# A change to a kernel

A Trainium2 kernel in raw Bass. Each change is traced through the code before it is run; then its result is given, and at the end why.

## The inputs

From the reference program:

~~~python
kernel_name = 'mk_xattn_seq_d1_seqx_r4_64a91f'
~~~

The reference program's inputs, by name, type and shape:

~~~text
x: float32 [16, 112, 320]
ctx_2048: float32 [16, 375, 512]
fside_S_0: float32 [112]
L0_xattn_W_q: float32 [320, 320]
L0_xattn_W_k: float32 [512, 320]
L0_xattn_W_v: float32 [512, 320]
L0_xattn_W_k_ip: float32 [512, 320]
L0_xattn_W_v_ip: float32 [512, 320]
L0_xattn_W_out: float32 [320, 320]
L0_xattn_b_out: float32 [320]
~~~

## The kernel

This version passes the check below. Parts that the changes do not touch are left out, as marked.

~~~python
import concourse.bass as bass
from concourse import mybir
from concourse.alu_op_type import AluOpType as ALU
from contextlib import ExitStack
F32 = mybir.dt.float32
F16 = mybir.dt.float16
ACT = mybir.ActivationFunctionType
AX = mybir.AxisListType
B, S, C = 16, 112, 320
T, E = 375, 512
NIP = 4
TX = T - NIP
H = 20
DH = C // H
P = 128
EC = E // P
CC = (C + P - 1) // P
CR = C - (CC - 1) * P
TC = T // 3
NT = 3
TROWS = [min(TC, TX - i * TC) for i in range(NT)]
NG = C // 32
HH = H // 2
VW = DH + 1 + NIP
OW = HH * 2 * VW
HALF_W = OW + HH * NIP
EPS = 1e-12
SEM_SCALE = 0.5
W_UP = 64.0
G_DOWN = 1.0 / 64.0
Q_SCALE = DH ** -0.5
NM = 11
PIECES_K, PIECE_Q, PIECES_G, PIECE_GT, PIECES_V = (0, 1, 2), 3, (4, 5, 6), 7, (8, 9, 10)
MAKE_STEP = {0: 0, 2: 1, 4: 2, 6: 3, 8: 4, 10: 5, 12: 6, 13: 7, 14: 8, 16: 9, 18: 10}
NX = 4
PIECES_TEXT, PIECE_X = (0, 1, 2), 3
TURN_STEP = {1: 0, 3: 1, 5: 2, 7: 3}
NF = 4
FINISH_STEP = {9: 0, 11: 1, 15: 2, 17: 3}
VALS_STEP, NORM_STEP = 0, 1
POW_STEPS = (2, 3, 4, 5)
ARG_STEP, EXP_STEP, PROB_STEP = 6, 7, 8
TEXT_OUT_STEP = 8
K_IP_STEP, RESIDUAL_STEP = 1, 19
POW_HEADS = H // len(POW_STEPS)
SP_ = P
TP = 3 * P
FINAL_CHAIN = 11
SETUP_CHAIN = 3
def channels(j):
    return P if j < CC - 1 else CR
class Batch:
    def __init__(self, n, odd, pair):
        self.n, self.odd, self.pair = n, odd, pair
    def next(self):
        return Batch(self.n + 1, 1 - self.odd, self.pair + self.odd)
    def last(self):
        return Batch(self.n - 1, 1 - self.odd, self.pair - (1 - self.odd))
def build(nc, x, ctx, mask, w_q, w_k, w_v, w_k_ip, w_v_ip, w_out, b_out, out):
    scratch = nc.dram_tensor("v_ip_scratch", (B * NIP, C), F32, kind="Internal").ap()
    stack = ExitStack()
    with stack:
        def sb(name, shape, dt=F32):
            return stack.enter_context(nc.sbuf_tensor(name, shape, dt))
        def ps(name, shape):
            return stack.enter_context(nc.psum_tensor(name, shape, F32))
        def sem(name):
            return stack.enter_context(nc.semaphore(name))
# ... lines 69 to 72 left out
        q_mask = sb("q_mask", [P, 2])
        mask_sb = sb("mask_sb", [S, 1])
        bias_sb = sb("bias_sb", [S, C])
        wq_sb = sb("wq_sb", [P, CC, CC * P])
        wo_sb = sb("wo_sb", [P, CC, C])
        w_raw = sb("w_raw", [P, EC, 4, C])
        w_hi = sb("w_hi", [P, EC, 2, C], F16)
        w_lo = sb("w_lo", [P, EC, 2, C], F16)
        ip_rows = sb("ip_rows", [B * NIP, E])
# ... lines 82 to 93 left out
        x_bias = [sb(f"x_bias{i}", [S, C]) for i in range(2)]
        text_hi = [sb(f"text_hi{i}", [P, EC, TP], F16) for i in range(2)]
        text_lo = [sb(f"text_lo{i}", [P, EC, TP], F16) for i in range(2)]
        x_T = sb("x_T", [P, CC, S])
        k_hi = sb("k_hi", [P, CC, T], F16)
        k_lo = sb("k_lo", [P, CC, T], F16)
        q_hi = sb("q_hi", [P, CC, 2, SP_], F16)
# ... lines 101 to 114 left out
        quad = [sb(f"quad{i}", [S, H]) for i in range(2)]
        half_sb = [sb(f"half_sb{i}", [S, 2, HALF_W]) for i in range(2)]
        vals = sb("vals", [S, H, VW])
        rsum = sb("rsum", [S, H])
        nrm = sb("nrm", [S, 4, H])
        fused = sb("fused", [S, H, NIP])
        fmax = sb("fmax", [S, 3, H])
        fexp = sb("fexp", [S, H, NIP])
        fprob = sb("fprob", [S, H, NIP])
        fprob_T = sb("fprob_T", [H * NIP, S])
        text_out = sb("text_out", [S, C])
        attn = sb("attn", [S, CC * P])
        attn_T = sb("attn_T", [P, CC, S])
        out_sb = sb("out_sb", [S, C])
        ps_score = [ps(f"ps_score{i}", [P, 512]) for i in range(2)]
        ps_pT = ps("ps_pT", [P, 512])
# ... lines 131 to 133 left out
        ps_light = ps("ps_light", [P, 512])
        s_w = [sem(f"s_w{i}") for i in range(4)]
        s_wq, s_wo, s_ip = sem("s_wq"), sem("s_wo"), sem("s_ip")
# ... lines 137 to 143 left out
        s_zero, s_const, s_qmask, s_wsplit_hi, s_wsplit_lo = (sem(n) for n in ("s_zero", "s_const", "s_qmask", "s_wsplit_hi", "s_wsplit_lo"))
        s_pool_set, s_fill, s_ipsq, s_ipdiag = sem("s_pool_set"), sem("s_fill"), sem("s_ipsq"), sem("s_ipdiag")
        s_setup_pe, s_setup_ev = sem("s_setup_pe"), sem("s_setup_ev")
        s_prep, s_prep_hi, s_prep_lo = sem("s_prep"), sem("s_prep_hi"), sem("s_prep_lo")
# ... lines 148 to 150 left out
        s_pT, s_pT_hi, s_pT_lo = sem("s_pT"), sem("s_pT_hi"), sem("s_pT_lo")
        s_prob_16, s_dual = sem("s_prob_16"), sem("s_dual")
        s_gram, s_val, s_quad, s_half = sem("s_gram"), sem("s_val"), sem("s_quad"), sem("s_half")
        s_vals, s_chain, s_n2, s_rn, s_rsum = sem("s_vals"), sem("s_chain"), sem("s_n2"), sem("s_rn"), sem("s_rsum")
        s_fin_arg, s_fin_exp, s_fprob = sem("s_fin_arg"), sem("s_fin_exp"), sem("s_fprob")
        s_text_out, s_fin, s_fin_ev = sem("s_text_out"), sem("s_fin"), sem("s_fin_ev")
        SETUP_BANKS = (ps_prep, ps_gram[0], ps_gram[1])
        TURN_BANKS = (*ps_score, ps_pT, ps_light)
        block = stack.enter_context(nc.Block())
        def reached(eng, s, value):
            if not (isinstance(value, int) and value <= 0):
                eng.wait_ge(s, value)
        def all_batches(eng, body, tail):
            pairs = B // 2
            body(Batch(0, 0, 0), True, True, False)
            body(Batch(1, 1, 0), True, True, True)
            with eng.Fori(1, pairs - 1) as i:
                body(Batch(2 * i, 0, i), True, True, True)
                body(Batch(2 * i + 1, 1, i), True, True, True)
            body(Batch(B - 2, 0, pairs - 1), True, False, True)
            body(Batch(B - 1, 1, pairs - 1), False, False, True)
            tail(Batch(B, 0, pairs))
# ... lines 173 to 218 left out
            def body(b, prepare, turning, finishing):
                if turning:
                    load_ctx(b.next().next())
                    load_x(b.next().next())
                if isinstance(b.n, int) and b.n == 0:
                    spread_v_ip()
                if prepare:
                    stack_kq(b.next())
            all_batches(sp, body, lambda b: None)
        @block.gpsimd
        def _(pool):
            for x_ in x_sb:
                nc.gpsimd.memset(x_[:, C:CC * P], 0.0)
            nc.gpsimd.memset(wq_sb[:, :, C:CC * P], 0.0).then_inc(s_zero, 1)
            nc.gpsimd.memset(ident[:, :], 0.0)
            nc.gpsimd.memset(head_rows[:, :, :], 1.0).then_inc(s_fill, 1)
            pool.wait_ge(s_fill, 1)
# ... lines 236 to 281 left out
            def end(f, step):
                if step == VALS_STEP:
                    hs = half_sb[f.odd]
                    pool.wait_ge(s_half, 2 * f.n + 2)
                    reached(pool, s_text_out, f.n)
                    reached(pool, s_fin_arg, f.n)
                    for half in range(2):
                        o = hs[:, half, 0:OW].rearrange("s (h w) -> s h w", w=2 * VW)
                        last = nc.gpsimd.tensor_tensor(vals[:, half * HH:(half + 1) * HH, :], o[:, :, 0:VW], o[:, :, VW:2 * VW], ALU.add)
                    last.then_inc(s_vals, 1)
                if step in POW_STEPS:
                    h0 = POW_STEPS.index(step) * POW_HEADS
                    pool.wait_ge(s_n2, f.n + 1)
                    nc.gpsimd.tensor_tensor(nrm[:, 3, h0:h0 + POW_HEADS], nrm[:, 2, h0:h0 + POW_HEADS],
                                            minus_half[0:S, 0:POW_HEADS], ALU.pow).then_inc(s_rn, 1)
                if step == TEXT_OUT_STEP:
# ... lines 298 to 302 left out
            def body(b, prepare, turning, finishing):
                for h in range(H):
                    if h + 1 < H:
                        duals(b, h + 1)
                    elif prepare:
                        duals(b.next(), 0)
                    if finishing:
                        end(b.last(), h)
                    if prepare and h == K_IP_STEP:
                        batch_k_ip(b.next())
                    if prepare and h == RESIDUAL_STEP:
                        residual(b.next())
            def tail(b):
                for step in range(TEXT_OUT_STEP + 1):
                    end(b.last(), step)
            all_batches(pool, body, tail)
        @block.tensor
        def _(pe):
            def split3(dst, parts_l, parts_r, chunks):
                n, total = 0, 3 * chunks
                for c in range(chunks):
                    for a, b_ in ((0, 0), (0, 1), (1, 0)):
                        last = nc.tensor.matmul(dst, parts_l(a, c), parts_r(b_, c), start=(n == 0), stop=(n == total - 1))
                        n += 1
                return last
            w = (w_hi, w_lo)
            def light_bank_free(turned, finished):
                reached(pe, s_turn_lo, turned)
                reached(pe, s_turn_hi, turned)
                reached(pe, s_fin_ev, finished)
# ... lines 333 to 347 left out
            def make(a, k, banks=(ps_prep,)):
# ... lines 349 to 363 left out
                                  lambda h_, e: text[h_][:, e, 0:TX], EC)
                elif k == PIECE_Q:
                    for j in range(CC):
                        for c in range(CC):
                            last = nc.tensor.matmul(bank[:, j * S:(j + 1) * S], wq_sb[0:channels(c), c, j * P:(j + 1) * P],
                                                    x_T[0:channels(c), c, :], start=(c == 0), stop=(c == CC - 1))
                elif k in PIECES_G:
                    i = k - PIECES_G[0]
                    m, n0 = TROWS[i], i * TC
# ... lines 373 to 385 left out
            def scores(b, h):
                g = H * b.n + h
                if h == 0:
                    pe.wait_ge(s_kst[b.odd], 256 * (b.pair + 1))
                    pe.wait_ge(s_qst[b.odd], 256 * (b.pair + 1))
                reached(pe, s_prob, g - 1)
                nc.tensor.matmul(ps_score[h % 2][:, 0:TX], q_st[b.odd][:, h // 2, h % 2, :], k_st[b.odd][:, h // 2, 0:TX],
                                 start=True, stop=True).then_inc(s_score, 1)
# ... lines 394 to 434 left out
                                 k_st[b.odd][:, h // 2, TX:T], start=True, stop=True, skip_group_check=True).then_inc(s_val, 1)
            def finish(f, k):
                if k == 0:
                    pe.wait_ge(s_fprob, f.n + 1)
                    last = nc.tensor.transpose(ps_light[0:H * NIP, 0:S], fprob[:, :, :].rearrange("s h n -> s (h n)"), ident[0:S, 0:S])
                elif k == 1:
                    pe.wait_ge(s_vip_in, 16 * H)
                    last = nc.tensor.matmul(ps_light[0:S, 0:C], fprob_T[:, :], vip_diag[:, f.n, :] if isinstance(f.n, int)
                                            else vip_diag[:, bass.ds(f.n, 1), :].rearrange("p a c -> p (a c)"), start=True, stop=True)
                elif k == 2:
                    for c in range(CC):
                        last = nc.tensor.transpose(ps_light[:, c * S:(c + 1) * S], attn[:, c * P:(c + 1) * P], ident[0:S, 0:S])
                else:
                    pe.wait_ge(s_wo, 32)
                    for c in range(CC):
                        last = nc.tensor.matmul(ps_light[0:S, 0:C], attn_T[0:channels(c), c, :], wo_sb[0:channels(c), c, :],
                                                start=(c == 0), stop=(c == CC - 1))
                last.then_inc(s_fin, 1)
            start, second = Batch(0, 0, 0), Batch(1, 1, 0)
            pe.wait_ge(s_const, 1)
            for k in range(NX):
                turn(start, k, TURN_BANKS)
            pe.wait_ge(s_ip, 16 * NIP)
            for e in range(EC):
                last = nc.tensor.transpose(ps_val[:, e * 64:(e + 1) * 64], ip_rows[:, e * P:(e + 1) * P], ident[0:64, 0:64])
            last.then_inc(s_setup_pe, 1)
            pe.wait_ge(s_wsplit_lo, 1)
            for k in PIECES_K:
                make(start, k, SETUP_BANKS)
            pe.wait_ge(s_wq, 32)
            make(start, PIECE_Q, SETUP_BANKS)
            pe.wait_ge(s_setup_ev, 1)
            pe.wait_ge(s_w[2], 16)
            for j in range(CC):
                for e in range(EC):
                    last = nc.tensor.matmul(ps_light[0:channels(j), j * 64:(j + 1) * 64], w_raw[:, e, 2, j * P:j * P + channels(j)],
                                            ip_T[:, e, :], start=(e == 0), stop=(e == EC - 1))
            last.then_inc(s_setup_pe, 1)
            pe.wait_ge(s_const, 3)
            for k in (*PIECES_G, PIECE_GT):
                make(start, k, SETUP_BANKS)
            pe.wait_ge(s_w[3], 16)
            for e in range(EC):
                last = nc.tensor.matmul(ps_val[0:64, 0:C], ip_T[:, e, :], w_raw[:, e, 3, :], start=(e == 0), stop=(e == EC - 1))
            last.then_inc(s_setup_pe, 1)
            pe.wait_ge(s_ipdiag, 1)
            pe.wait_ge(s_setup_ev, 3)
            nc.tensor.matmul(ps_light[0:S, 0:64], ones[:, :], ip_diag[:, :], start=True, stop=True).then_inc(s_setup_pe, 1)
            pe.wait_ge(s_wsplit_lo, 2)
            for k in PIECES_V:
                make(start, k, SETUP_BANKS)
            pe.wait_ge(s_setup_ev, 5)
            for k in range(NX):
                turn(second, k, TURN_BANKS)
            light_bank_free(2 * NX, 0)
            pe.wait_ge(s_prep_lo, NM)
            scores(start, 0)
            scores(start, 1)
            transposes(start, 0)
            def body(b, prepare, turning, finishing):
                turned, finished = (NX * (b.n + 2) if turning else NX * B), (NF * (b.n - 1) if finishing else 0)
                for h in range(H):
                    if h + 2 < H:
# ... lines 498 to 515 left out
            def tail(b):
                for k in range(NF):
                    light_bank_free(NX * B, NF * (B - 1) + k)
                    finish(b.last(), k)
            all_batches(pe, body, tail)
        @block.scalar
        def _(act):
            def turn_hi(a, k, banks=(ps_light,)):
                bank = banks[k % len(banks)]
                act.wait_ge(s_turn, NX * a.n + k + 1)
                if k in PIECES_TEXT:
                    i = k - PIECES_TEXT[0]
                    last = nc.scalar.activation(text_hi[a.odd][:, :, i * TC:(i + 1) * TC],
                                                bank[:, 0:EC * TC].rearrange("p (e t) -> p e t", t=TC), ACT.Copy)
                else:
                    last = nc.scalar.activation(x_T[:, 0:CC - 1, :].rearrange("p c s -> p (c s)"), bank[:, 0:(CC - 1) * S], ACT.Copy)
                last.then_inc(s_turn_hi, 1)
            def make_hi(a, k, banks=(ps_prep,)):
                bank = banks[k % len(banks)]
# ... lines 535 to 564 left out
            def exps(b, h):
                g = H * b.n + h
                act.wait_ge(s_low, g + 1)
                reached(act, s_dual, g - 3)
                nc.scalar.activation(prob[:, h % 4, 0:TX], ps_score[h % 2][0:S, 0:TX], ACT.Exp, bias=low[:, h % 4:h % 4 + 1],
                                     scale=-1.0).then_inc(s_prob, 1)
# ... lines 571 to 580 left out
            def half_out(b, half):
                act.wait_ge(s_val, H * b.n + (half + 1) * HH)
                if half == 0:
                    reached(act, s_text_out, b.n - 1)
                    reached(act, s_fin_arg, b.n - 1)
                nc.scalar.activation(half_sb[b.odd][:, half, :], ps_val[0:S, 0:HALF_W], ACT.Copy).then_inc(s_half, 1)
            def fin_exp(f):
                act.wait_ge(s_fin_arg, f.n + 1)
                reached(act, s_fprob, f.n)
                nc.scalar.activation(fexp[:, :, :], fused[:, :, :], ACT.Exp).then_inc(s_fin_exp, 1)
            def store(f):
                act.wait_ge(s_fin_ev, NF * (f.n + 1))
                act.dma_start(out[f.n, :, :], out_sb[:, :]).then_inc(s_store, 16)
            w_drams = (w_k, w_v, w_k_ip, w_v_ip)
# ... lines 595 to 597 left out
                    act.wait_ge(s_zero, 1)
                    load_rows(act, wq_sb, w_q, s_wq)
            start = Batch(0, 0, 0)
            def split_weight(i):
                act.wait_ge(s_w[i], 16)
                nc.scalar.activation(w_hi[:, :, i, :], w_raw[:, :, i, :], ACT.Copy, scale=W_UP).then_inc(s_wsplit_hi, 1)
            for k in range(NX):
                turn_hi(start, k, TURN_BANKS)
            split_weight(0)
            act.wait_ge(s_qmask, 1)
            for k in (*PIECES_K, PIECE_Q):
                make_hi(start, k, SETUP_BANKS)
            split_weight(1)
            for k in (*PIECES_G, PIECE_GT, *PIECES_V):
                make_hi(start, k, SETUP_BANKS)
            for k in range(NX):
                turn_hi(Batch(1, 1, 0), k, TURN_BANKS)
            exps(start, 0)
            probs_hi(start, 0)
            exps(start, 1)
            halve(start, 0)
            def body(b, prepare, turning, finishing):
                for h in range(H):
                    if h + 1 < H:
                        probs_hi(b, h + 1)
# ... lines 623 to 637 left out
                        turn_hi(b.next().next(), TURN_STEP[h])
                    if finishing and h == EXP_STEP:
                        fin_exp(b.last())
                    if finishing and h == H - 1:
                        store(b.last())
            def tail(b):
                fin_exp(b.last())
                store(b.last())
                act.wait_ge(s_store, 16 * B)
            all_batches(act, body, tail)
        @block.vector
        def _(dve):
            def low_part(out_, psum, scale, hi):
                return nc.vector.scalar_tensor_tensor(out=out_, in0=psum, scalar=scale, in1=hi, op0=ALU.mult, op1=ALU.subtract)
            def turn_lo(a, k, banks=(ps_light,)):
                bank = banks[k % len(banks)]
                dve.wait_ge(s_turn_hi, NX * a.n + k + 1)
                if k in PIECES_TEXT:
                    i = k - PIECES_TEXT[0]
                    hi, lo = (t[a.odd][:, :, i * TC:(i + 1) * TC] for t in (text_hi, text_lo))
                    last = nc.vector.tensor_tensor(lo, bank[:, 0:EC * TC].rearrange("p (e t) -> p e t", t=TC), hi, ALU.subtract)
                else:
                    last = nc.vector.tensor_copy(x_T[:, CC - 1, :], bank[:, (CC - 1) * S:CC * S])
                last.then_inc(s_turn_lo, 1)
            def make_lo(a, k, banks=(ps_prep,)):
                bank = banks[k % len(banks)]
# ... lines 664 to 696 left out
            def minimum(b, h):
                g = H * b.n + h
                dve.wait_ge(s_score, g + 1)
                reached(dve, s_prob, g - 3)
                nc.vector.tensor_reduce(low[:, h % 4:h % 4 + 1], ps_score[h % 2][0:S, 0:TX], AX.X, ALU.min).then_inc(s_low, 1)
            def probs_lo(b, h):
                g = H * b.n + h
                dve.wait_ge(s_pT_hi, g + 1)
                nc.vector.tensor_tensor(pT_lo[:, h % 2, :, 0:S], ps_pT[0:TC, 0:NT * S].rearrange("p (c s) -> p c s", s=S),
                                        pT_hi[:, h % 2, :, 0:S], ALU.subtract).then_inc(s_pT_lo, 1)
# ... lines 707 to 710 left out
                nc.vector.tensor_tensor_reduce(out=quad_junk[:, h % 2, :], in0=ps_gram[h % 2][0:S, 0:TX], in1=dual[:, h % 2, :], scale=1.0,
                                               scalar=0.0, op0=ALU.mult, op1=ALU.add,
                                               accum_out=quad[b.odd][:, h:h + 1]).then_inc(s_quad, 1)
            def chain(f, k, ins):
                ins.then_inc(s_chain, 1)
                dve.wait_ge(s_chain, FINAL_CHAIN * f.n + SETUP_CHAIN + k + 1)
            def soft(f, part):
                def over_ip(v):
                    return v.unsqueeze(2).to_broadcast([S, H, NIP])
                if part == 0:
                    dve.wait_ge(s_vals, f.n + 1)
                    dve.wait_ge(s_quad, H * (f.n + 1))
                    reached(dve, s_text_out, f.n)
                    chain(f, 0, nc.vector.reciprocal(rsum[:, :], vals[:, :, DH]))
                    chain(f, 1, nc.vector.tensor_tensor(nrm[:, 0, :], quad[f.odd][:, :], rsum[:, :], ALU.mult))
                    chain(f, 2, nc.vector.tensor_tensor(nrm[:, 1, :], nrm[:, 0, :], rsum[:, :], ALU.mult))
                    nc.vector.tensor_scalar(nrm[:, 2, :], nrm[:, 1, :], 2.0 / G_DOWN, EPS * EPS, ALU.mult, ALU.max).then_inc(s_n2, 1)
                elif part == 1:
                    dve.wait_ge(s_rn, len(POW_STEPS) * (f.n + 1))
                    reached(dve, s_fin_exp, f.n)
                    chain(f, 3, nc.vector.tensor_tensor(nrm[:, 0, :], nrm[:, 3, :], rsum[:, :], ALU.mult))
                    chain(f, 4, nc.vector.tensor_tensor(fused[:, :, :], vals[:, :, DH + 1:VW], over_ip(nrm[:, 0, :]), ALU.mult))
                    inv = ip_inv[:, :, bass.ds(f.n, 1)].rearrange("s n b -> s b n").to_broadcast([S, H, NIP])
                    chain(f, 5, nc.vector.tensor_tensor(fused[:, :, :], fused[:, :, :], inv, ALU.mult))
                    ip_score = half_sb[f.odd][:, :, OW:HALF_W].rearrange("s a (h n) -> s a h n", n=NIP)
                    halves = fused[:, :, :].rearrange("s (a h) n -> s a h n", a=2)
                    chain(f, 6, nc.vector.tensor_tensor(halves, halves, ip_score, ALU.subtract))
                    chain(f, 7, nc.vector.tensor_reduce(fmax[:, 0, :], fused[:, :, :], AX.X, ALU.max))
                    nc.vector.tensor_tensor(fused[:, :, :], fused[:, :, :], over_ip(fmax[:, 0, :]), ALU.subtract).then_inc(s_fin_arg, 1)
                else:
                    dve.wait_ge(s_fin_exp, f.n + 1)
                    reached(dve, s_fin, NF * f.n)
                    chain(f, 8, nc.vector.tensor_reduce(fmax[:, 1, :], fexp[:, :, :], AX.X, ALU.add))
                    chain(f, 9, nc.vector.reciprocal(fmax[:, 2, :], fmax[:, 1, :]))
                    chain(f, 10, nc.vector.tensor_scalar(fmax[:, 1, :], fmax[:, 2, :], mask_sb[:, 0:1], None, ALU.mult))
                    nc.vector.tensor_tensor(fprob[:, :, :], fexp[:, :, :], over_ip(fmax[:, 1, :]), ALU.mult).then_inc(s_fprob, 1)
            def finish(f, k):
                dve.wait_ge(s_fin, NF * f.n + k + 1)
                if k == 0:
                    last = nc.vector.tensor_copy(fprob_T[:, :], ps_light[0:H * NIP, 0:S])
                elif k == 1:
                    dve.wait_ge(s_text_out, f.n + 1)
                    last = nc.vector.tensor_tensor(attn[:, 0:C], ps_light[0:S, 0:C], text_out[:, :], ALU.add)
                elif k == 2:
                    last = nc.vector.tensor_copy(attn_T[:, :, :].rearrange("p c s -> p (c s)"), ps_light[:, 0:CC * S])
                else:
                    reached(dve, s_store, 16 * f.n)
                    last = nc.vector.tensor_tensor(out_sb[:, :], ps_light[0:S, 0:C], x_bias[f.odd][:, :], ALU.add)
                last.then_inc(s_fin_ev, 1)
            start = Batch(0, 0, 0)
            dve.wait_ge(s_const, 2)
            nc.vector.tensor_reduce(q_mask[:, :], head_rows[:, :, :], AX.X, ALU.add).then_inc(s_chain, 1)
            dve.wait_ge(s_chain, 1)
            nc.vector.tensor_scalar(q_mask[:, :], q_mask[:, :], -Q_SCALE, None, ALU.mult).then_inc(s_qmask, 1)
            for k in range(NX):
                turn_lo(start, k, TURN_BANKS)
            dve.wait_ge(s_setup_pe, 1)
            nc.vector.tensor_copy(ip_T[:, :, :].rearrange("p e t -> p (e t)"), ps_val[:, 0:EC * 64]).then_inc(s_setup_ev, 1)
            dve.wait_ge(s_wsplit_hi, 1)
            low_part(w_lo[:, :, 0, :], w_raw[:, :, 0, :], W_UP, w_hi[:, :, 0, :]).then_inc(s_wsplit_lo, 1)
            dve.wait_ge(s_ip, 16 * NIP)
            nc.vector.tensor_tensor_reduce(out=ip_sq[:, :], in0=ip_rows[:, :], in1=ip_rows[:, :], scale=1.0, scalar=0.0,
                                           op0=ALU.mult, op1=ALU.add, accum_out=ip_norm[:, 0:1]).then_inc(s_chain, 1)
            dve.wait_ge(s_chain, 2)
            nc.vector.tensor_scalar(ip_norm[:, 1:2], ip_norm[:, 0:1], EPS * EPS, None, ALU.max).then_inc(s_ipsq, 1)
            for k in (*PIECES_K, PIECE_Q):
                make_lo(start, k, SETUP_BANKS)
            dve.wait_ge(s_setup_pe, 2)
            dve.wait_ge(s_const, 3)
            for m, c0, c1 in ((P, 0, CC - 1), (CR, CC - 1, CC)):
# ... lines 781 to 792 left out
            nc.vector.tensor_scalar(ip_diag[:, :], ident[0:64, 0:64], ip_norm[:, 3:4], None, ALU.mult).then_inc(s_ipdiag, 1)
            dve.wait_ge(s_setup_pe, 3)
            nc.vector.tensor_copy(vip_rows[:, :], ps_val[0:64, 0:C]).then_inc(s_setup_ev, 1)
            dve.wait_ge(s_wsplit_hi, 2)
            low_part(w_lo[:, :, 1, :], w_raw[:, :, 1, :], W_UP, w_hi[:, :, 1, :]).then_inc(s_wsplit_lo, 1)
            dve.wait_ge(s_setup_pe, 4)
            nc.vector.tensor_copy(ip_inv[:, :, :].rearrange("s n b -> s (n b)"), ps_light[0:S, 0:64]).then_inc(s_setup_ev, 1)
            for k in PIECES_V:
                make_lo(start, k, SETUP_BANKS)
            for k in range(NX):
                turn_lo(Batch(1, 1, 0), k, TURN_BANKS)
            dve.wait_ge(s_small, 32)
            minimum(start, 0)
            minimum(start, 1)
            probs_lo(start, 0)
            def body(b, prepare, turning, finishing):
                for h in range(H):
                    if h + 2 < H:
                        minimum(b, h + 2)
                    elif prepare:
                        minimum(b.next(), h + 2 - H)
                    if prepare and h - 1 in MAKE_STEP:
                        make_lo(b.next(), MAKE_STEP[h - 1])
                    if turning and h - 1 in TURN_STEP:
                        turn_lo(b.next().next(), TURN_STEP[h - 1])
# ... lines 818 to 820 left out
                        probs_lo(b, h + 1)
                    elif prepare:
                        probs_lo(b.next(), 0)
                    quadratic(b, h)
                    if finishing and h in (NORM_STEP, ARG_STEP, PROB_STEP):
                        soft(b.last(), (NORM_STEP, ARG_STEP, PROB_STEP).index(h))
            def tail(b):
                for part in range(3):
                    soft(b.last(), part)
                for k in range(NF):
                    finish(b.last(), k)
            all_batches(dve, body, tail)
_INS = ['x', 'ctx_2048', 'fside_S_0', 'L0_xattn_W_q', 'L0_xattn_W_k', 'L0_xattn_W_v', 'L0_xattn_W_k_ip', 'L0_xattn_W_v_ip',
        'L0_xattn_W_out', 'L0_xattn_b_out']
def kernel(**inputs):
# ... lines 836 to 840 left out
    for name in _INS:
        a = np.ascontiguousarray(inputs[name])
        arrays[f"in_{name}"] = a
        args.append(nc.dram_tensor(f"in_{name}", a.shape, mybir.dt.from_np(a.dtype), kind="ExternalInput").ap())
    args.append(nc.dram_tensor("out_0", (B, S, C), F32, kind="ExternalOutput").ap())
# ... lines 846 to 849 left out
~~~

## The check

Each version is built for the chip and then run in the instruction-level simulator with its race detector on. The run must end, and the outputs must be finite and agree with the reference within bounds. A version can fail by a data race, a semaphore race, a deadlock, NaN or inf, wrong values, a read of memory that it has not written, or a refusal by the build. The simulator fills memory that was never written with NaN and refuses most reads of bytes that still belong to an earlier tile.

## Change 1, to the kernel above

~~~diff
--- before.py
+++ after.py
@@ -36,17 +36,18 @@
 PIECES_TEXT, PIECE_X = (0, 1, 2), 3
 TURN_STEP = {1: 0, 3: 1, 5: 2, 7: 3}
 NF = 4
-FINISH_STEP = {9: 0, 11: 1, 15: 2, 17: 3}
-VALS_STEP, NORM_STEP = 0, 1
-POW_STEPS = (2, 3, 4, 5)
-ARG_STEP, EXP_STEP, PROB_STEP = 6, 7, 8
+FINISH_STEP = {10: 0, 11: 1, 15: 2, 17: 3}
+VALS_STEP, POW_STEPS, EXP_STEP = 0, (2, 3, 4, 5), 8
+SOFT_AT = {(1, 0): 0, (1, 1): 1, (1, 2): 2, (2, 0): 3,
+           (6, 0): 4, (6, 1): 5, (6, 2): 6, (7, 0): 7, (7, 1): 8, (7, 2): 9,
+           (9, 0): 10, (9, 1): 11, (9, 2): 12, (10, 0): 13}
+SOFT = len(SOFT_AT)
+SOFT_NORMS, SOFT_ARGS = 4, 10
 TEXT_OUT_STEP = 8
 K_IP_STEP, RESIDUAL_STEP = 1, 19
 POW_HEADS = H // len(POW_STEPS)
 SP_ = P
 TP = 3 * P
-FINAL_CHAIN = 11
-SETUP_CHAIN = 3
 def channels(j):
     return P if j < CC - 1 else CR
 class Batch:
@@ -75,6 +76,10 @@
         bias_sb = sb("bias_sb", [S, C])
         wq_sb = sb("wq_sb", [P, CC, CC * P])
         wo_sb = sb("wo_sb", [P, CC, C])
+        wq_hi = sb("wq_hi", [P, CC, CC * P], F16)
+        wq_lo = sb("wq_lo", [P, CC, CC * P], F16)
+        wo_hi = sb("wo_hi", [P, CC, C], F16)
+        wo_lo = sb("wo_lo", [P, CC, C], F16)
         w_raw = sb("w_raw", [P, EC, 4, C])
         w_hi = sb("w_hi", [P, EC, 2, C], F16)
         w_lo = sb("w_lo", [P, EC, 2, C], F16)
@@ -94,7 +99,8 @@
         x_bias = [sb(f"x_bias{i}", [S, C]) for i in range(2)]
         text_hi = [sb(f"text_hi{i}", [P, EC, TP], F16) for i in range(2)]
         text_lo = [sb(f"text_lo{i}", [P, EC, TP], F16) for i in range(2)]
-        x_T = sb("x_T", [P, CC, S])
+        x_hi = sb("x_hi", [P, CC, S], F16)
+        x_lo = sb("x_lo", [P, CC, S], F16)
         k_hi = sb("k_hi", [P, CC, T], F16)
         k_lo = sb("k_lo", [P, CC, T], F16)
         q_hi = sb("q_hi", [P, CC, 2, SP_], F16)
@@ -124,7 +130,8 @@
         fprob_T = sb("fprob_T", [H * NIP, S])
         text_out = sb("text_out", [S, C])
         attn = sb("attn", [S, CC * P])
-        attn_T = sb("attn_T", [P, CC, S])
+        attn_hi = sb("attn_hi", [P, CC, S], F16)
+        attn_lo = sb("attn_lo", [P, CC, S], F16)
         out_sb = sb("out_sb", [S, C])
         ps_score = [ps(f"ps_score{i}", [P, 512]) for i in range(2)]
         ps_pT = ps("ps_pT", [P, 512])
@@ -151,8 +158,8 @@
         s_pT, s_pT_hi, s_pT_lo = sem("s_pT"), sem("s_pT_hi"), sem("s_pT_lo")
         s_prob_16, s_dual = sem("s_prob_16"), sem("s_dual")
         s_gram, s_val, s_quad, s_half = sem("s_gram"), sem("s_val"), sem("s_quad"), sem("s_half")
-        s_vals, s_chain, s_n2, s_rn, s_rsum = sem("s_vals"), sem("s_chain"), sem("s_n2"), sem("s_rn"), sem("s_rsum")
-        s_fin_arg, s_fin_exp, s_fprob = sem("s_fin_arg"), sem("s_fin_exp"), sem("s_fprob")
+        s_vals, s_chain, s_soft, s_rn = sem("s_vals"), sem("s_chain"), sem("s_soft"), sem("s_rn")
+        s_fin_exp, s_attn_hi = sem("s_fin_exp"), sem("s_attn_hi")
         s_text_out, s_fin, s_fin_ev = sem("s_text_out"), sem("s_fin"), sem("s_fin_ev")
         SETUP_BANKS = (ps_prep, ps_gram[0], ps_gram[1])
         TURN_BANKS = (*ps_score, ps_pT, ps_light)
@@ -229,7 +236,10 @@
         def _(pool):
             for x_ in x_sb:
                 nc.gpsimd.memset(x_[:, C:CC * P], 0.0)
-            nc.gpsimd.memset(wq_sb[:, :, C:CC * P], 0.0).then_inc(s_zero, 1)
+            nc.gpsimd.memset(wq_sb[:, 0:CC - 1, C:CC * P], 0.0)
+            for w_ in (wq_sb, wo_sb):
+                last = nc.gpsimd.memset(w_[:, CC - 1, :], 0.0)
+            last.then_inc(s_zero, 1)
             nc.gpsimd.memset(ident[:, :], 0.0)
             nc.gpsimd.memset(head_rows[:, :, :], 1.0).then_inc(s_fill, 1)
             pool.wait_ge(s_fill, 1)
@@ -284,14 +294,14 @@
                     hs = half_sb[f.odd]
                     pool.wait_ge(s_half, 2 * f.n + 2)
                     reached(pool, s_text_out, f.n)
-                    reached(pool, s_fin_arg, f.n)
+                    reached(pool, s_soft, SOFT * (f.n - 1) + SOFT_ARGS)
                     for half in range(2):
                         o = hs[:, half, 0:OW].rearrange("s (h w) -> s h w", w=2 * VW)
                         last = nc.gpsimd.tensor_tensor(vals[:, half * HH:(half + 1) * HH, :], o[:, :, 0:VW], o[:, :, VW:2 * VW], ALU.add)
                     last.then_inc(s_vals, 1)
                 if step in POW_STEPS:
                     h0 = POW_STEPS.index(step) * POW_HEADS
-                    pool.wait_ge(s_n2, f.n + 1)
+                    pool.wait_ge(s_soft, SOFT * f.n + SOFT_NORMS)
                     nc.gpsimd.tensor_tensor(nrm[:, 3, h0:h0 + POW_HEADS], nrm[:, 2, h0:h0 + POW_HEADS],
                                             minus_half[0:S, 0:POW_HEADS], ALU.pow).then_inc(s_rn, 1)
                 if step == TEXT_OUT_STEP:
@@ -364,9 +374,8 @@
                                   lambda h_, e: text[h_][:, e, 0:TX], EC)
                 elif k == PIECE_Q:
                     for j in range(CC):
-                        for c in range(CC):
-                            last = nc.tensor.matmul(bank[:, j * S:(j + 1) * S], wq_sb[0:channels(c), c, j * P:(j + 1) * P],
-                                                    x_T[0:channels(c), c, :], start=(c == 0), stop=(c == CC - 1))
+                        last = split3(bank[:, j * S:(j + 1) * S], lambda h_, c: (wq_hi, wq_lo)[h_][0:channels(c), c, j * P:(j + 1) * P],
+                                      lambda h_, c: (x_hi, x_lo)[h_][0:channels(c), c, :], CC)
                 elif k in PIECES_G:
                     i = k - PIECES_G[0]
                     m, n0 = TROWS[i], i * TC
@@ -435,7 +444,7 @@
                                  k_st[b.odd][:, h // 2, TX:T], start=True, stop=True, skip_group_check=True).then_inc(s_val, 1)
             def finish(f, k):
                 if k == 0:
-                    pe.wait_ge(s_fprob, f.n + 1)
+                    pe.wait_ge(s_soft, SOFT * (f.n + 1))
                     last = nc.tensor.transpose(ps_light[0:H * NIP, 0:S], fprob[:, :, :].rearrange("s h n -> s (h n)"), ident[0:S, 0:S])
                 elif k == 1:
                     pe.wait_ge(s_vip_in, 16 * H)
@@ -445,52 +454,52 @@
                     for c in range(CC):
                         last = nc.tensor.transpose(ps_light[:, c * S:(c + 1) * S], attn[:, c * P:(c + 1) * P], ident[0:S, 0:S])
                 else:
-                    pe.wait_ge(s_wo, 32)
-                    for c in range(CC):
-                        last = nc.tensor.matmul(ps_light[0:S, 0:C], attn_T[0:channels(c), c, :], wo_sb[0:channels(c), c, :],
-                                                start=(c == 0), stop=(c == CC - 1))
+                    pe.wait_ge(s_wsplit_lo, 4)
+                    last = split3(ps_light[0:S, 0:C], lambda h_, c: (attn_hi, attn_lo)[h_][0:channels(c), c, :],
+                                  lambda h_, c: (wo_hi, wo_lo)[h_][0:channels(c), c, :], CC)
                 last.then_inc(s_fin, 1)
             start, second = Batch(0, 0, 0), Batch(1, 1, 0)
             pe.wait_ge(s_const, 1)
             for k in range(NX):
                 turn(start, k, TURN_BANKS)
+            pe.wait_ge(s_wsplit_lo, 1)
+            for k in PIECES_K:
+                make(start, k, SETUP_BANKS)
             pe.wait_ge(s_ip, 16 * NIP)
             for e in range(EC):
                 last = nc.tensor.transpose(ps_val[:, e * 64:(e + 1) * 64], ip_rows[:, e * P:(e + 1) * P], ident[0:64, 0:64])
             last.then_inc(s_setup_pe, 1)
-            pe.wait_ge(s_wsplit_lo, 1)
-            for k in PIECES_K:
-                make(start, k, SETUP_BANKS)
-            pe.wait_ge(s_wq, 32)
+            pe.wait_ge(s_wsplit_lo, 2)
             make(start, PIECE_Q, SETUP_BANKS)
+            for k in range(NX):
+                turn(second, k, TURN_BANKS)
+            pe.wait_ge(s_const, 3)
+            make(start, PIECES_G[0], SETUP_BANKS)
             pe.wait_ge(s_setup_ev, 1)
             pe.wait_ge(s_w[2], 16)
+            light_bank_free(2 * NX, 0)
             for j in range(CC):
                 for e in range(EC):
                     last = nc.tensor.matmul(ps_light[0:channels(j), j * 64:(j + 1) * 64], w_raw[:, e, 2, j * P:j * P + channels(j)],
                                             ip_T[:, e, :], start=(e == 0), stop=(e == EC - 1))
             last.then_inc(s_setup_pe, 1)
-            pe.wait_ge(s_const, 3)
-            for k in (*PIECES_G, PIECE_GT):
+            for k in (*PIECES_G[1:], PIECE_GT):
                 make(start, k, SETUP_BANKS)
             pe.wait_ge(s_w[3], 16)
             for e in range(EC):
                 last = nc.tensor.matmul(ps_val[0:64, 0:C], ip_T[:, e, :], w_raw[:, e, 3, :], start=(e == 0), stop=(e == EC - 1))
             last.then_inc(s_setup_pe, 1)
+            pe.wait_ge(s_wsplit_lo, 3)
+            for k in PIECES_V:
+                make(start, k, SETUP_BANKS)
             pe.wait_ge(s_ipdiag, 1)
             pe.wait_ge(s_setup_ev, 3)
             nc.tensor.matmul(ps_light[0:S, 0:64], ones[:, :], ip_diag[:, :], start=True, stop=True).then_inc(s_setup_pe, 1)
-            pe.wait_ge(s_wsplit_lo, 2)
-            for k in PIECES_V:
-                make(start, k, SETUP_BANKS)
-            pe.wait_ge(s_setup_ev, 5)
-            for k in range(NX):
-                turn(second, k, TURN_BANKS)
-            light_bank_free(2 * NX, 0)
-            pe.wait_ge(s_prep_lo, NM)
             scores(start, 0)
             scores(start, 1)
             transposes(start, 0)
+            pe.wait_ge(s_prep_lo, NM)
+            pe.wait_ge(s_setup_ev, 5)
             def body(b, prepare, turning, finishing):
                 turned, finished = (NX * (b.n + 2) if turning else NX * B), (NF * (b.n - 1) if finishing else 0)
                 for h in range(H):
@@ -528,7 +537,7 @@
                     last = nc.scalar.activation(text_hi[a.odd][:, :, i * TC:(i + 1) * TC],
                                                 bank[:, 0:EC * TC].rearrange("p (e t) -> p e t", t=TC), ACT.Copy)
                 else:
-                    last = nc.scalar.activation(x_T[:, 0:CC - 1, :].rearrange("p c s -> p (c s)"), bank[:, 0:(CC - 1) * S], ACT.Copy)
+                    last = nc.scalar.activation(x_hi[:, :, :].rearrange("p c s -> p (c s)"), bank[:, 0:CC * S], ACT.Copy)
                 last.then_inc(s_turn_hi, 1)
             def make_hi(a, k, banks=(ps_prep,)):
                 bank = banks[k % len(banks)]
@@ -582,12 +591,15 @@
                 act.wait_ge(s_val, H * b.n + (half + 1) * HH)
                 if half == 0:
                     reached(act, s_text_out, b.n - 1)
-                    reached(act, s_fin_arg, b.n - 1)
+                    reached(act, s_soft, SOFT * (b.n - 2) + SOFT_ARGS)
                 nc.scalar.activation(half_sb[b.odd][:, half, :], ps_val[0:S, 0:HALF_W], ACT.Copy).then_inc(s_half, 1)
             def fin_exp(f):
-                act.wait_ge(s_fin_arg, f.n + 1)
-                reached(act, s_fprob, f.n)
+                act.wait_ge(s_soft, SOFT * f.n + SOFT_ARGS)
+                reached(act, s_soft, SOFT * f.n)
                 nc.scalar.activation(fexp[:, :, :], fused[:, :, :], ACT.Exp).then_inc(s_fin_exp, 1)
+            def attn_out(f):
+                act.wait_ge(s_fin, NF * f.n + 3)
+                nc.scalar.activation(attn_hi[:, :, :].rearrange("p c s -> p (c s)"), ps_light[:, 0:CC * S], ACT.Copy).then_inc(s_attn_hi, 1)
             def store(f):
                 act.wait_ge(s_fin_ev, NF * (f.n + 1))
                 act.dma_start(out[f.n, :, :], out_sb[:, :]).then_inc(s_store, 16)
@@ -598,24 +610,27 @@
                     act.wait_ge(s_zero, 1)
                     load_rows(act, wq_sb, w_q, s_wq)
             start = Batch(0, 0, 0)
-            def split_weight(i):
-                act.wait_ge(s_w[i], 16)
-                nc.scalar.activation(w_hi[:, :, i, :], w_raw[:, :, i, :], ACT.Copy, scale=W_UP).then_inc(s_wsplit_hi, 1)
+            def split_weight(hi, raw, s, loads):
+                act.wait_ge(s, 16 * loads)
+                nc.scalar.activation(hi, raw, ACT.Copy, scale=W_UP).then_inc(s_wsplit_hi, 1)
             for k in range(NX):
                 turn_hi(start, k, TURN_BANKS)
-            split_weight(0)
+            split_weight(w_hi[:, :, 0, :], w_raw[:, :, 0, :], s_w[0], 1)
+            split_weight(wq_hi[:, :, :], wq_sb[:, :, :], s_wq, 2)
             act.wait_ge(s_qmask, 1)
-            for k in (*PIECES_K, PIECE_Q):
+            for k in PIECES_K:
                 make_hi(start, k, SETUP_BANKS)
-            split_weight(1)
+            split_weight(w_hi[:, :, 1, :], w_raw[:, :, 1, :], s_w[1], 1)
+            make_hi(start, PIECE_Q, SETUP_BANKS)
+            for k in range(NX):
+                turn_hi(Batch(1, 1, 0), k, TURN_BANKS)
             for k in (*PIECES_G, PIECE_GT, *PIECES_V):
                 make_hi(start, k, SETUP_BANKS)
-            for k in range(NX):
-                turn_hi(Batch(1, 1, 0), k, TURN_BANKS)
             exps(start, 0)
             probs_hi(start, 0)
             exps(start, 1)
             halve(start, 0)
+            split_weight(wo_hi[:, :, :], wo_sb[:, :, :], s_wo, 2)
             def body(b, prepare, turning, finishing):
                 for h in range(H):
                     if h + 1 < H:
@@ -638,10 +653,13 @@
                         turn_hi(b.next().next(), TURN_STEP[h])
                     if finishing and h == EXP_STEP:
                         fin_exp(b.last())
+                    if finishing and FINISH_STEP.get(h) == 2:
+                        attn_out(b.last())
                     if finishing and h == H - 1:
                         store(b.last())
             def tail(b):
                 fin_exp(b.last())
+                attn_out(b.last())
                 store(b.last())
                 act.wait_ge(s_store, 16 * B)
             all_batches(act, body, tail)
@@ -657,7 +675,8 @@
                     hi, lo = (t[a.odd][:, :, i * TC:(i + 1) * TC] for t in (text_hi, text_lo))
                     last = nc.vector.tensor_tensor(lo, bank[:, 0:EC * TC].rearrange("p (e t) -> p e t", t=TC), hi, ALU.subtract)
                 else:
-                    last = nc.vector.tensor_copy(x_T[:, CC - 1, :], bank[:, (CC - 1) * S:CC * S])
+                    hi, lo = (t[:, :, :].rearrange("p c s -> p (c s)") for t in (x_hi, x_lo))
+                    last = nc.vector.tensor_tensor(lo, bank[:, 0:CC * S], hi, ALU.subtract)
                 last.then_inc(s_turn_lo, 1)
             def make_lo(a, k, banks=(ps_prep,)):
                 bank = banks[k % len(banks)]
@@ -711,39 +730,51 @@
                 nc.vector.tensor_tensor_reduce(out=quad_junk[:, h % 2, :], in0=ps_gram[h % 2][0:S, 0:TX], in1=dual[:, h % 2, :], scale=1.0,
                                                scalar=0.0, op0=ALU.mult, op1=ALU.add,
                                                accum_out=quad[b.odd][:, h:h + 1]).then_inc(s_quad, 1)
-            def chain(f, k, ins):
-                ins.then_inc(s_chain, 1)
-                dve.wait_ge(s_chain, FINAL_CHAIN * f.n + SETUP_CHAIN + k + 1)
-            def soft(f, part):
+            def soft(f, k):
                 def over_ip(v):
                     return v.unsqueeze(2).to_broadcast([S, H, NIP])
-                if part == 0:
+                v, reduce, pair = nc.vector, nc.vector.tensor_reduce, nc.vector.tensor_tensor
+                if k:
+                    reached(dve, s_soft, SOFT * f.n + k)
+                if k == 0:
                     dve.wait_ge(s_vals, f.n + 1)
                     dve.wait_ge(s_quad, H * (f.n + 1))
                     reached(dve, s_text_out, f.n)
-                    chain(f, 0, nc.vector.reciprocal(rsum[:, :], vals[:, :, DH]))
-                    chain(f, 1, nc.vector.tensor_tensor(nrm[:, 0, :], quad[f.odd][:, :], rsum[:, :], ALU.mult))
-                    chain(f, 2, nc.vector.tensor_tensor(nrm[:, 1, :], nrm[:, 0, :], rsum[:, :], ALU.mult))
-                    nc.vector.tensor_scalar(nrm[:, 2, :], nrm[:, 1, :], 2.0 / G_DOWN, EPS * EPS, ALU.mult, ALU.max).then_inc(s_n2, 1)
-                elif part == 1:
+                    last = v.reciprocal(rsum[:, :], vals[:, :, DH])
+                elif k == 1:
+                    last = pair(nrm[:, 0, :], quad[f.odd][:, :], rsum[:, :], ALU.mult)
+                elif k == 2:
+                    last = pair(nrm[:, 1, :], nrm[:, 0, :], rsum[:, :], ALU.mult)
+                elif k == 3:
+                    last = v.tensor_scalar(nrm[:, 2, :], nrm[:, 1, :], 2.0 / G_DOWN, EPS * EPS, ALU.mult, ALU.max)
+                elif k == 4:
                     dve.wait_ge(s_rn, len(POW_STEPS) * (f.n + 1))
                     reached(dve, s_fin_exp, f.n)
-                    chain(f, 3, nc.vector.tensor_tensor(nrm[:, 0, :], nrm[:, 3, :], rsum[:, :], ALU.mult))
-                    chain(f, 4, nc.vector.tensor_tensor(fused[:, :, :], vals[:, :, DH + 1:VW], over_ip(nrm[:, 0, :]), ALU.mult))
+                    last = pair(nrm[:, 0, :], nrm[:, 3, :], rsum[:, :], ALU.mult)
+                elif k == 5:
+                    last = pair(fused[:, :, :], vals[:, :, DH + 1:VW], over_ip(nrm[:, 0, :]), ALU.mult)
+                elif k == 6:
                     inv = ip_inv[:, :, bass.ds(f.n, 1)].rearrange("s n b -> s b n").to_broadcast([S, H, NIP])
-                    chain(f, 5, nc.vector.tensor_tensor(fused[:, :, :], fused[:, :, :], inv, ALU.mult))
+                    last = pair(fused[:, :, :], fused[:, :, :], inv, ALU.mult)
+                elif k == 7:
                     ip_score = half_sb[f.odd][:, :, OW:HALF_W].rearrange("s a (h n) -> s a h n", n=NIP)
                     halves = fused[:, :, :].rearrange("s (a h) n -> s a h n", a=2)
-                    chain(f, 6, nc.vector.tensor_tensor(halves, halves, ip_score, ALU.subtract))
-                    chain(f, 7, nc.vector.tensor_reduce(fmax[:, 0, :], fused[:, :, :], AX.X, ALU.max))
-                    nc.vector.tensor_tensor(fused[:, :, :], fused[:, :, :], over_ip(fmax[:, 0, :]), ALU.subtract).then_inc(s_fin_arg, 1)
-                else:
+                    last = pair(halves, halves, ip_score, ALU.subtract)
+                elif k == 8:
+                    last = reduce(fmax[:, 0, :], fused[:, :, :], AX.X, ALU.max)
+                elif k == 9:
+                    last = pair(fused[:, :, :], fused[:, :, :], over_ip(fmax[:, 0, :]), ALU.subtract)
+                elif k == 10:
                     dve.wait_ge(s_fin_exp, f.n + 1)
+                    last = reduce(fmax[:, 1, :], fexp[:, :, :], AX.X, ALU.add)
+                elif k == 11:
+                    last = v.reciprocal(fmax[:, 2, :], fmax[:, 1, :])
+                elif k == 12:
+                    last = v.tensor_scalar(fmax[:, 1, :], fmax[:, 2, :], mask_sb[:, 0:1], None, ALU.mult)
+                else:
                     reached(dve, s_fin, NF * f.n)
-                    chain(f, 8, nc.vector.tensor_reduce(fmax[:, 1, :], fexp[:, :, :], AX.X, ALU.add))
-                    chain(f, 9, nc.vector.reciprocal(fmax[:, 2, :], fmax[:, 1, :]))
-                    chain(f, 10, nc.vector.tensor_scalar(fmax[:, 1, :], fmax[:, 2, :], mask_sb[:, 0:1], None, ALU.mult))
-                    nc.vector.tensor_tensor(fprob[:, :, :], fexp[:, :, :], over_ip(fmax[:, 1, :]), ALU.mult).then_inc(s_fprob, 1)
+                    last = pair(fprob[:, :, :], fexp[:, :, :], over_ip(fmax[:, 1, :]), ALU.mult)
+                last.then_inc(s_soft, 1)
             def finish(f, k):
                 dve.wait_ge(s_fin, NF * f.n + k + 1)
                 if k == 0:
@@ -752,29 +783,39 @@
                     dve.wait_ge(s_text_out, f.n + 1)
                     last = nc.vector.tensor_tensor(attn[:, 0:C], ps_light[0:S, 0:C], text_out[:, :], ALU.add)
                 elif k == 2:
-                    last = nc.vector.tensor_copy(attn_T[:, :, :].rearrange("p c s -> p (c s)"), ps_light[:, 0:CC * S])
+                    dve.wait_ge(s_attn_hi, f.n + 1)
+                    hi, lo = (t[:, :, :].rearrange("p c s -> p (c s)") for t in (attn_hi, attn_lo))
+                    last = nc.vector.tensor_tensor(lo, ps_light[:, 0:CC * S], hi, ALU.subtract)
                 else:
                     reached(dve, s_store, 16 * f.n)
-                    last = nc.vector.tensor_tensor(out_sb[:, :], ps_light[0:S, 0:C], x_bias[f.odd][:, :], ALU.add)
+                    last = nc.vector.scalar_tensor_tensor(out=out_sb[:, :], in0=ps_light[0:S, 0:C], scalar=1.0 / W_UP, in1=x_bias[f.odd][:, :],
+                                                          op0=ALU.mult, op1=ALU.add)
                 last.then_inc(s_fin_ev, 1)
             start = Batch(0, 0, 0)
             dve.wait_ge(s_const, 2)
             nc.vector.tensor_reduce(q_mask[:, :], head_rows[:, :, :], AX.X, ALU.add).then_inc(s_chain, 1)
             dve.wait_ge(s_chain, 1)
-            nc.vector.tensor_scalar(q_mask[:, :], q_mask[:, :], -Q_SCALE, None, ALU.mult).then_inc(s_qmask, 1)
+            nc.vector.tensor_scalar(q_mask[:, :], q_mask[:, :], -Q_SCALE / W_UP, None, ALU.mult).then_inc(s_qmask, 1)
             for k in range(NX):
                 turn_lo(start, k, TURN_BANKS)
+            def split_weight(n, lo, raw, hi):
+                dve.wait_ge(s_wsplit_hi, n + 1)
+                low_part(lo, raw, W_UP, hi).then_inc(s_wsplit_lo, 1)
+            split_weight(0, w_lo[:, :, 0, :], w_raw[:, :, 0, :], w_hi[:, :, 0, :])
+            split_weight(1, wq_lo[:, :, :], wq_sb[:, :, :], wq_hi[:, :, :])
+            for k in PIECES_K:
+                make_lo(start, k, SETUP_BANKS)
             dve.wait_ge(s_setup_pe, 1)
             nc.vector.tensor_copy(ip_T[:, :, :].rearrange("p e t -> p (e t)"), ps_val[:, 0:EC * 64]).then_inc(s_setup_ev, 1)
-            dve.wait_ge(s_wsplit_hi, 1)
-            low_part(w_lo[:, :, 0, :], w_raw[:, :, 0, :], W_UP, w_hi[:, :, 0, :]).then_inc(s_wsplit_lo, 1)
+            split_weight(2, w_lo[:, :, 1, :], w_raw[:, :, 1, :], w_hi[:, :, 1, :])
+            make_lo(start, PIECE_Q, SETUP_BANKS)
+            for k in range(NX):
+                turn_lo(Batch(1, 1, 0), k, TURN_BANKS)
             dve.wait_ge(s_ip, 16 * NIP)
             nc.vector.tensor_tensor_reduce(out=ip_sq[:, :], in0=ip_rows[:, :], in1=ip_rows[:, :], scale=1.0, scalar=0.0,
                                            op0=ALU.mult, op1=ALU.add, accum_out=ip_norm[:, 0:1]).then_inc(s_chain, 1)
             dve.wait_ge(s_chain, 2)
             nc.vector.tensor_scalar(ip_norm[:, 1:2], ip_norm[:, 0:1], EPS * EPS, None, ALU.max).then_inc(s_ipsq, 1)
-            for k in (*PIECES_K, PIECE_Q):
-                make_lo(start, k, SETUP_BANKS)
             dve.wait_ge(s_setup_pe, 2)
             dve.wait_ge(s_const, 3)
             for m, c0, c1 in ((P, 0, CC - 1), (CR, CC - 1, CC)):
@@ -793,24 +834,25 @@
             nc.vector.tensor_scalar(ip_diag[:, :], ident[0:64, 0:64], ip_norm[:, 3:4], None, ALU.mult).then_inc(s_ipdiag, 1)
             dve.wait_ge(s_setup_pe, 3)
             nc.vector.tensor_copy(vip_rows[:, :], ps_val[0:64, 0:C]).then_inc(s_setup_ev, 1)
-            dve.wait_ge(s_wsplit_hi, 2)
-            low_part(w_lo[:, :, 1, :], w_raw[:, :, 1, :], W_UP, w_hi[:, :, 1, :]).then_inc(s_wsplit_lo, 1)
+            for k in PIECES_V:
+                make_lo(start, k, SETUP_BANKS)
             dve.wait_ge(s_setup_pe, 4)
             nc.vector.tensor_copy(ip_inv[:, :, :].rearrange("s n b -> s (n b)"), ps_light[0:S, 0:64]).then_inc(s_setup_ev, 1)
-            for k in PIECES_V:
-                make_lo(start, k, SETUP_BANKS)
-            for k in range(NX):
-                turn_lo(Batch(1, 1, 0), k, TURN_BANKS)
             dve.wait_ge(s_small, 32)
             minimum(start, 0)
             minimum(start, 1)
             probs_lo(start, 0)
+            split_weight(3, wo_lo[:, :, :], wo_sb[:, :, :], wo_hi[:, :, :])
             def body(b, prepare, turning, finishing):
+                def softly(h, place):
+                    if finishing and (h, place) in SOFT_AT:
+                        soft(b.last(), SOFT_AT[h, place])
                 for h in range(H):
                     if h + 2 < H:
                         minimum(b, h + 2)
                     elif prepare:
                         minimum(b.next(), h + 2 - H)
+                    softly(h, 0)
                     if prepare and h - 1 in MAKE_STEP:
                         make_lo(b.next(), MAKE_STEP[h - 1])
                     if turning and h - 1 in TURN_STEP:
@@ -821,12 +863,12 @@
                         probs_lo(b, h + 1)
                     elif prepare:
                         probs_lo(b.next(), 0)
+                    softly(h, 1)
                     quadratic(b, h)
-                    if finishing and h in (NORM_STEP, ARG_STEP, PROB_STEP):
-                        soft(b.last(), (NORM_STEP, ARG_STEP, PROB_STEP).index(h))
+                    softly(h, 2)
             def tail(b):
-                for part in range(3):
-                    soft(b.last(), part)
+                for k in range(SOFT):
+                    soft(b.last(), k)
                 for k in range(NF):
                     finish(b.last(), k)
             all_batches(dve, body, tail)
~~~

### Trace

1. Hunks, in order.
- Constants: `FINISH_STEP` 9→10 for piece 0. `SOFT_AT` has 14 entries, `SOFT_NORMS` is 4 and `SOFT_ARGS` is 10. The chain constants go.
- Buffers: f16 hi/lo pairs for wq, wo, x and attn. `x_T` and `attn_T` go.
- Semaphores: `s_soft` and `s_attn_hi` come. `s_n2`, `s_rsum`, `s_fin_arg` and `s_fprob` go.
- Pool: memsets of the last chunk of `wq_sb` and `wo_sb`; two waits move to `s_soft`.
- PE: PIECE_Q and finish 3 use `split3`; the setup order changes.
- ACT: `x_hi`, `attn_out`, four weight splits, new setup order.
- DVE: `soft` in 14 steps, `attn_lo`, a 1/64 in the output, q_mask over `W_UP`, new setup order.

2. Are all bytes that the splits read written? `wq_sb` chunks 0 and 1 get columns 0:320 by load and 320:384 by `wq_sb[:, 0:CC - 1, C:CC * P]`. Chunk 2 is zeroed on all 128 partitions, then rows 0:64 are loaded. `wo_sb` chunk 2 is zeroed the same way. The splits wait for `16 * loads` = 32, the value PE used before. No NaN reaches the hi/lo copies.

3. Does a load race with the new memsets? For wq, `act.wait_ge(s_zero, 1)` precedes `load_rows(act, wq_sb, w_q, s_wq)`, and the increment sits on the last memset. For wo, rows 0:64 of chunk 2 are written by both memset and load. The line that issues the wo load is left out (the body of `load_rows` too), so whether it follows `s_zero` cannot be read. This stays an open risk, not a finding.

4. Scales. wq_hi+wq_lo = 64·wq, so the Q product is 64 times larger, and `-Q_SCALE / W_UP` takes it back. wo carries 64, and `scalar=1.0 / W_UP` acts on the PSUM product before `x_bias` is added. `split3` keeps hi·hi, hi·lo and lo·hi, with start only at n=0 and stop at n=8 for 3 chunks. The three j groups of PIECE_Q share a bank but run one after another. The Trainium skill's PSUM page says that `first_mm` clears bits, not data, so finished groups keep their sums.

5. x_hi/x_lo are single. For batch n+2, the turn is at h=7, and make of Q for n+1 is at h=6 on PE. `turn_hi` waits `s_turn`, which PE raises after that Q matmul; the Trainium skill's TensorE page has matmuls complete in program order. `turn_lo` waits `s_turn_hi`. In setup, make Q comes before `turn(second, ...)`. The overwrite is ordered.

6. Setup as queues. PE: turn(0), K, ip transposes, Q, turn(1), G0, k_ip, G1, G2, GT, vip, V, ones, scores. ACT: turn_hi(0), splits w0 and wq, K, split w1, Q, turn_hi(1), G, GT, V. DVE: turn_lo(0), splits 0 and 1, K, ip_T, split 2, Q, turn_lo(1), norms, k_ip, vip, V, ip_inv. The G make_lo calls must be in the omitted lines, since NM counts them.
PE needs `s_wsplit_lo` 1, 2, 3, and all are raised by DVE before it depends on later PE work: split 2 needs only ACT's split of w1, after make_hi K. ACT and DVE take Q, turn(1) and G in PE's order. Banks are k%3: 4→1, 5→2, 6→0, 7→1. GT needs G0 evacuated after k_ip, already issued. No cycle is visible. The order of second's loads against stack_kq(start) on SP is left out.

7. ps_light in setup: turn(1) piece 3, then `light_bank_free(2 * NX, 0)` before k_ip. The ones matmul waits `s_setup_ev` 3. The five increments fit ip_T, two k_ip halves, vip_rows and ip_inv. ps_score and ps_pT are written by scores and transposes after the same 8 turns. ps_prep, ps_gram and ps_val wait for `s_prep_lo` NM and `s_setup_ev` 5, which now stand after transposes but before the body. Those early calls use other banks. Closed.

8. `s_soft` counts. Batch 0: k=0 waits for none of its own and k=1..13 wait 1..13; the end is 14. Batch 1: k=1 waits 15. Batch 15 ends at 224. Norms: 14f+4 follows k=3, which writes `nrm[:, 2, :]`. Args: 14f+10 follows k=9, the last write of `fused`. PE waits 14(f+1), after fprob. Pool before vals(f) waits 14(f-1)+10, past the vals reads of k=0 and 5; f=0 gives -4 and is skipped. half_out waits 14(b-2)+10, past k=7 of b-2; b=2 gives 10. Only DVE increments it. Each same-engine read after write has its wait, as the Trainium skill's VectorE page requires.

9. Hidden text_out reads rsum and formerly had no visible `s_rsum` producer, so nothing there can have waited on it. Pool's wait for 14f+4 covers k=0. rsum is rewritten only after `reached(dve, s_text_out, f.n)`. quad[f.odd] is read at (1,1), while batch b writes the other parity.

10. Can the new places deadlock? (1,0): vals(f) comes from Pool at h=0, whose half_out needs val of f,19, with PE's inputs already given. `minimum(b, 3)` precedes the soft step, so ACT's exps(3) is fed. (6,0) needs Pool's four pow steps, h=2..5, the last of them behind duals(b,6); the minimums of heads 6 and 7 ran at h=4 and h=5. ACT fin_exp at h=8 needs k=9 at (7,2); k=10 at (9,0) needs fin_exp.
(10,0): k=13 follows `minimum(b, 12)`, and PE's scores(b,12) opens its h=10; finish 0 then finds 14(f+1). The PE and DVE lines that dispatch on FINISH_STEP are left out. Step 10 is now also a MAKE step, and an if/elif there would matter, but the printed DVE and ACT dispatches are separate ifs. Finish 1 at h=11 needs DVE's evacuation of piece 0, after minimum(b,13), which PE has already fed. No cycle is seen.

11. attn_out. ACT at h=15 waits `NF * f.n + 3`, raised by PE finish 2. DVE waits `s_attn_hi` f+1 before reading ps_light, so the two never read the bank together; the Trainium skill's PSUM page counts even two readers as a collision. Finish 3 needs `s_fin_ev` 4f+3, which follows both. The old attn_hi was read by finish 3 of f-1, before `s_fin` 4f+3 in PE order. The tail runs fin_exp, attn_out, store on ACT and soft 0..13, finish 0..3 on DVE. The counts meet.

12. Operands: the f16 outputs are all in SBUF, the PSUM inputs are one per instruction, and start partitions are 0. Growth is 4608 + 3840 = 8448 bytes per partition, with x and attn unchanged at 1344 each. The full total cannot be formed from the printed declarations.

13. Weighing: no printed line yields a fault. The riskiest new access with its closing line shown is `attn_out` reading ps_light beside DVE, closed by `dve.wait_ge(s_attn_hi, f.n + 1)`. The wo memset against its unseen load is the main doubt and would be a data race; SP's load order and the unseen FINISH dispatch come after it. The forecast is a pass.

Verdict before the run: it passes the check (chance of passing: 71 in 100).

### Result

The version passed the check.

## Why change 1 passed

A near version failed with a data race:

~~~text
RaceCondition: Serialization hazard (Pool instruction with Q7 core 4 writing SBUF partitions 64-79 then Pool instruction with Q7 core 0 writing SBUF partitions 64-79): the earlier instruction is Pool instruction #7 and engine Pool is only synchronized with Pool instructions through #4 when the current instruction issues; two Q7 cores both reading, or both writing, the same 16 SBUF partitions at the same time can corrupt data and hang the Pool engine (seen on trn2 hardware). Make the Pool engine wait for the earlier instruction's completion before it issues the current one.
Earlier instruction:
[cut]
~~~

From that version to this one:

~~~diff
--- before.py
+++ after.py
@@ -237,8 +237,8 @@
             for x_ in x_sb:
                 nc.gpsimd.memset(x_[:, C:CC * P], 0.0)
-            nc.gpsimd.memset(wq_sb[:, :, C:CC * P], 0.0)
+            nc.gpsimd.memset(wq_sb[:, 0:CC - 1, C:CC * P], 0.0)
             for w_ in (wq_sb, wo_sb):
-                nc.gpsimd.memset(w_[CR:P, CC - 1, :], 0.0)
-            nc.gpsimd.nop().then_inc(s_zero, 1)
+                last = nc.gpsimd.memset(w_[:, CC - 1, :], 0.0)
+            last.then_inc(s_zero, 1)
             nc.gpsimd.memset(ident[:, :], 0.0)
             nc.gpsimd.memset(head_rows[:, :, :], 1.0).then_inc(s_fill, 1)
~~~

The easiest place to break is Pool's zeroing of the last weight chunks. The near version used `nc.gpsimd.memset(w_[CR:P, CC - 1, :], 0.0)`. CR is 64, so that operand starts at partition 64 and Q7 core 0 writes partitions 64-79. The wq memset before it starts at partition 0, so core 4 writes those same partitions. The message names exactly these two roles, with the earlier access in Pool instruction #7 and Pool synchronized only through #4. The likely pair is that wq memset and the first CR:P memset.

The deciding rule comes from the message: two cores writing the same 16 partitions need a wait between them; the message speaks of partitions, not of bytes. In the likely pair some bytes are also the same: columns 320:384 of chunk 2 of `wq_sb` on partitions 64-127. The Trainium skill's GPSIMD page agrees that consecutive Pool instructions are no barrier between cores.

The passing line `last = nc.gpsimd.memset(w_[:, CC - 1, :], 0.0)` starts at partition 0. Each core then keeps its own partitions across these weight memsets, and the wq memset, now `wq_sb[:, 0:CC - 1, C:CC * P]`, no longer shares bytes with the memset of chunk 2, so no wait is needed.

`last.then_inc(s_zero, 1)` also puts the signal on an engine instruction. The near version's increment on `nop()` is no completion signal by the skill's PSUM page. The printed part of the message does not report it, and its effect is not run.

On a chip. No chip run of this version is shown, and a pass in the simulator leaves that open.

The trace in hindsight. The forecast was right. Steps 2 and 3 reached the right lines and found the bytes written on all 128 partitions, but they considered only coverage and the DMA loads. Which Q7 core serves a partition was never considered, so the risk shown by the near version was not closed. Step 13 named `attn_out` as the riskiest access instead.



The pass settles, for the simulator, the doubt of step 3 about the wo load against its memset, and those of steps 6 and 10 about SP's load order and the unseen FINISH dispatch. Steps 6, 7 and 9 also leaned on left-out lines: the G make_lo calls, the two k_ip increments, and text_out reading rsum.

To carry over. When a change adds back-to-back Pool memsets, compare the start partitions of their operands: a slice starting at partition 64 after one that starts at 0 and runs past partition 63 puts two Q7 cores on the same 16 partitions unless a wait or an explicit drain separates them.
